# Raw Bass two-layer conditional recurrence kernel: GpSimd accumulate stream unrolled, and the Vector engine's per-unit step reworked for two-entry orders

A Trainium2 kernel in raw Bass, reviewed for correctness before it was run.

## The reference

~~~python
import numpy as np
import jax
import jax.numpy as jnp
def _softmax(x, axis=-1):
    return jax.nn.softmax(x, axis=axis)
def _gelu(x):
    return jax.nn.gelu(x, approximate=True)
def _silu(x):
    return jax.nn.silu(x)
def _sigmoid(x):
    return jax.nn.sigmoid(x)
def _layernorm(x, axis=-1, eps=1e-05):
    m = jnp.mean(x, axis=axis, keepdims=True)
    v = jnp.var(x, axis=axis, keepdims=True)
    return (x - m) / jnp.sqrt(v + eps)
def _scatter_add(tgt, idx, src, axis=0):
    return tgt.at[idx].add(src)
def _segment_sum(src, seg, n):
    return jax.ops.segment_sum(src, seg, n)
kernel_name = 'mk_cond_resid_d2_seqx_r2_7f5997'
def setup_inputs(seed: int=0):
    np.random.seed(seed)
    _w = jnp.asarray
    def _rec_inputs():
        import jax
        import jax.numpy as jnp
        _rk = jax.random.key(seed)
        x = -0.000125 + 0.9999 * jax.random.normal(jax.random.fold_in(_rk, 1), (8, 512, 512), jnp.float32)
        _lenS = 512 - jax.random.randint(jax.random.fold_in(_rk, 7), (8,), 0, max(1, 512 // 4) + 1, jnp.int32)
        _lenS2 = 512 - jax.random.randint(jax.random.fold_in(_rk, 8), (8,), 0, max(1, 512 // 4) + 1, jnp.int32)
        cond_1024 = 0.00513981 + 1.0024 * jax.random.normal(jax.random.fold_in(_rk, 11), (8, 512), jnp.float32)
        return (x, cond_1024)
    x, cond_1024 = _rec_inputs()
    def _L0_cond_setup():
        import jax, jax.numpy as jnp
        import numpy as np
        IN_FEATURES = 512
        OUT_FEATURES = 512
        BATCH = 32
        SEQ = 512
        EPS = 1e-08
        key = jax.random.key(seed)
        k1, k2, k3 = jax.random.split(key, 3)
        Efou = jax.random.normal(k1, (BATCH, SEQ, IN_FEATURES), dtype=jnp.float32)
        y = jax.random.normal(k2, (BATCH, IN_FEATURES), dtype=jnp.float32)
        weight = jax.random.normal(k3, (IN_FEATURES, OUT_FEATURES), dtype=jnp.float32)
        return {'Efou': Efou, 'y': y, 'weight': weight}
    _L0_cond_all = _L0_cond_setup()
    _L0_cond_in = {k: v for k, v in _L0_cond_all.items() if k in ('weight',)}
    del _L0_cond_all
    def _L1_cond_setup():
        import jax, jax.numpy as jnp
        import numpy as np
        EPS = 1e-08
        key = jax.random.key(seed)
        ks = jax.random.split(key, 8)
        B, S, D, H = (8, 1024, 512, 512)
        scale = 1.0 / np.sqrt(D)
        return {'input_seq': jax.random.normal(ks[0], (B, S, D), dtype=jnp.float32), 'initial_hidden': jax.random.normal(ks[1], (B, H), dtype=jnp.float32), 'W_f': jax.random.normal(ks[2], (H, D), dtype=jnp.float32) * scale, 'b_f': jnp.zeros((H,), dtype=jnp.float32), 'W_i': jax.random.normal(ks[3], (H, D), dtype=jnp.float32) * scale, 'b_i': jnp.zeros((H,), dtype=jnp.float32), 'W_h': jax.random.normal(ks[4], (H, D), dtype=jnp.float32) * scale, 'b_h': jnp.zeros((H,), dtype=jnp.float32)}
    _L1_cond_all = _L1_cond_setup()
    _L1_cond_in = {k: v for k, v in _L1_cond_all.items() if k in ('W_f', 'b_f', 'W_i', 'b_i', 'W_h', 'b_h')}
    del _L1_cond_all
    return {'x': x, 'cond_1024': cond_1024, 'L0_cond_weight': _L0_cond_in['weight'], 'L1_cond_W_f': _L1_cond_in['W_f'], 'L1_cond_b_f': _L1_cond_in['b_f'], 'L1_cond_W_i': _L1_cond_in['W_i'], 'L1_cond_b_i': _L1_cond_in['b_i'], 'L1_cond_W_h': _L1_cond_in['W_h'], 'L1_cond_b_h': _L1_cond_in['b_h']}
def reference(x, cond_1024, L0_cond_weight, L1_cond_W_f, L1_cond_b_f, L1_cond_W_i, L1_cond_b_i, L1_cond_W_h, L1_cond_b_h):
    import jax
    import jax.numpy as jnp
    def _L0_cond_ref(Efou, y, weight):
        import jax, jax.numpy as jnp
        import numpy as np
        IN_FEATURES = 512
        OUT_FEATURES = 512
        BATCH = 32
        SEQ = 512
        EPS = 1e-08
        scale = 1.0 / np.sqrt(np.float32(weight.shape[0]))
        ys = y * scale
        d = jax.lax.rsqrt(jnp.einsum('bi,io->bo', ys * ys, weight * weight) + EPS)
        out = jnp.einsum('bsi,io->bso', Efou * ys[:, None, :], weight) * d[:, None, :]
        return out
    def _L1_cond_ref(input_seq, initial_hidden, W_f, b_f, W_i, b_i, W_h, b_h):
        import jax, jax.numpy as jnp
        import numpy as np
        EPS = 1e-08
        forget_gate = jax.nn.sigmoid(jnp.einsum('bsd,hd->bsh', input_seq, W_f) + b_f)
        input_gate = jax.nn.sigmoid(jnp.einsum('bsd,hd->bsh', input_seq, W_i) + b_i)
        gate_sum = forget_gate + input_gate + EPS
        forget_norm = forget_gate / gate_sum
        input_norm = input_gate / gate_sum
        candidate = jnp.einsum('bsd,hd->bsh', input_seq, W_h) + b_h
        new_info = input_norm * candidate
        log_ret = jnp.log(forget_norm + EPS)
        log_cumprod = jnp.cumsum(log_ret, axis=1)
        B, _, H = log_cumprod.shape
        padded = jnp.concatenate([jnp.zeros((B, 1, H), dtype=log_cumprod.dtype), log_cumprod], axis=1)
        scaling = jnp.exp(log_cumprod[:, -1:, :] - padded[:, :-1, :])
        hidden = jnp.cumsum(scaling * new_info, axis=1)
        hidden = hidden + jnp.exp(log_cumprod) * initial_hidden[:, None, :]
        return hidden
    x = x + _L0_cond_ref(x, cond_1024, L0_cond_weight)
    x = x + _L1_cond_ref(x, cond_1024, L1_cond_W_f, L1_cond_b_f, L1_cond_W_i, L1_cond_b_i, L1_cond_W_h, L1_cond_b_h)
    return x
_drawn_inputs = setup_inputs
def setup_inputs(seed=0):
    import zlib
    import numpy as np
    out = dict(_drawn_inputs(seed))
    spreads = {'L1_cond_b_f': (0.0, 0.8), 'L1_cond_b_i': (0.0, 0.8), 'L1_cond_b_h': (0.0, 0.8)}
    factors = {'L1_cond_W_f': 6.228, 'L1_cond_W_i': 7.557, 'L1_cond_W_h': 4.47}
    for name, (base, spread) in spreads.items():
        noise = np.random.default_rng([zlib.crc32(name.encode()), seed]).standard_normal(out[name].shape)
        drawn = base * np.exp(spread * noise) if base else spread * noise
        out[name] = jnp.asarray(drawn.astype(out[name].dtype))
    for name, factor in factors.items():
        out[name] = (out[name] * factor).astype(out[name].dtype)
    return out
~~~

## The kernel before

This version deadlocked:

~~~text
DeadlockException: Deadlock detected!
simulate(): machine quiescent with 19 timeline(s) still parked — deadlock:
  core 0 I-1518: parked on SemWait { wait: SyncWait { sync_type: semaphore, id: 140, ant_name: Some("gsum_done"), wait_mode: sem_ge_imm, wait_value: Some(30), wait_reg: None }, receive_overhead_ns: 8 }
  core 0 I-1520: parked on DeviceAcquire { device: Engine { engine: Activation, component: WAIT_STAGE }, role: OTHER, parts: DeviceParts { mask: 65535, mode: 0 } }
  core 0 I-1522: parked on DeviceAcquire { device: Engine { engine: Activation, component: WAIT_STAGE }, role: OTHER, parts: DeviceParts { mask: 65535, mode: 0 } }
  core 0 I-157: parked on SemWait { wait: SyncWait { sync_type: semaphore, id: 158, ant_name: Some("tail_out_done"), wait_mode: sem_ge_imm, wait_value: Some(1), wait_reg: None }, receive_overhead_ns: 0 }
  core 0 I-2033: parked on SemWait { wait: SyncWait { sync_type: semaphore, id: 143, ant_name: Some("seed_done"), wait_mode: sem_ge_imm, wait_value: Some(15), wait_reg: None }, receive_overhead_ns: 7 }
  core 0 I-2035: parked on DeviceAcquire { device: Engine { engine: DVE, component: WAIT_STAGE }, role: OTHER, parts: DeviceParts { mask: 65535, mode: 0 } }
  core 0 I-2037: parked on DeviceAcquire { device: Engine { engine: DVE, component: WAIT_STAGE }, role: OTHER, parts: DeviceParts { mask: 65535, mode: 0 } }
[cut]
~~~

~~~python
from contextlib import ExitStack
import numpy as np
import concourse.bass as bass
from concourse import mybir
F32 = mybir.dt.float32
F32R = mybir.dt.float32r
ALU = mybir.AluOpType
ACT = mybir.ActivationFunctionType
P = 128
B, S, D = 8, 512, 512
KT = D // P
TU = 2
UNITS = B * KT // TU
GATES = 3
LAYER_EPS = 1e-8
GATE_EPS = 1e-8
Y_SCALE = float(np.float32(1.0) / np.sqrt(np.float32(D)))
LN_EXP_SET = "natural_log_exp_and_others"
def build(nc, x_d, y_d, bias_d, w_d, out_d):
    with ExitStack() as ctx:
        def sbuf(name, shape, dt=F32):
            return ctx.enter_context(nc.sbuf_tensor(name, shape, dt))
        def bank(name):
            return ctx.enter_context(nc.psum_tensor(name, [P, S], F32))
        def sem(name):
            return ctx.enter_context(nc.semaphore(name))
        w_hi = [sbuf(f"w_hi{m}", [P, KT, D], F32R) for m in range(1 + GATES)]
        w_lo = [sbuf(f"w_lo{m}", [P, KT, D], F32R) for m in range(1 + GATES)]
        y = sbuf("y", [P, KT, B])
        bias = sbuf("bias", [P, GATES, KT])
        ys = sbuf("ys", [P, KT, B])
        ys_sq = sbuf("ys_sq", [P, KT, B])
        ys_sq_parts = sbuf("ys_sq_parts", [P, KT, 2, B], F32R)
        demod_sum = sbuf("demod_sum", [P, KT, B])
        demod_root = sbuf("demod_root", [P, KT, B])
        demod_seed = sbuf("demod_seed", [P, KT, B])
        demod = sbuf("demod", [P, KT, B])
        x_in = [sbuf(f"x_in{p}", [P, KT, S]) for p in range(2)]
        xs_hi = [sbuf(f"xs_hi{p}", [P, KT, S], F32R) for p in range(2)]
        xs_lo = [sbuf(f"xs_lo{p}", [P, KT, S], F32R) for p in range(2)]
        x1 = [sbuf(f"x1_{p}", [P, KT, S]) for p in range(2)]
        x1_hi = [sbuf(f"x1_hi{p}", [P, KT, S], F32R) for p in range(2)]
        x1_lo = [sbuf(f"x1_lo{p}", [P, KT, S], F32R) for p in range(2)]
        work = sbuf("work", [P, 2, 5, TU, S])
        forget = [work[:, p, 0] for p in range(2)]
        value = [work[:, p, 1] for p in range(2)]
        gsum = [work[:, p, 2] for p in range(2)]
        seed = [work[:, p, 3] for p in range(2)]
        ret = [work[:, p, 4] for p in range(2)]
        even, odd = (work[:, p, 0:4].rearrange("p a t s -> p (a t) s") for p in range(2))
        stage = [x1[0][:], even[:, 0:KT], even[:, KT:2 * KT], odd[:, 0:KT]]
        w0_sq, w0_sq_hi, w0_sq_lo = x1[1], x1_hi[1], x1_lo[1]
        layer0_ps = [bank(f"layer0_ps{i}") for i in range(2)]
        gate_ps = [[bank(f"gate_ps{g}_{i}") for i in range(2)] for g in range(GATES)]
        demod_ps = gate_ps[2][0]
        early_ps = {(0, 0): layer0_ps[0], (0, 1): layer0_ps[1], (0, 2): gate_ps[0][0],
                    (0, 3): gate_ps[1][0], (1, 0): gate_ps[0][1], (1, 1): gate_ps[1][1]}
        late_cand_ps = [gate_ps[2][0], gate_ps[2][1], layer0_ps[0], layer0_ps[1]]
        y_loaded = sem("y_loaded")
        bias_loaded = sem("bias_loaded")
        w0_loaded = [sem(f"w0_loaded{kt}") for kt in range(KT)]
        w_loaded = [sem(f"w_loaded{m}") for m in range(1 + GATES)]
        x0_loaded = [sem(f"x0_loaded{kt}") for kt in range(KT)]
        x_loaded = [sem(f"x_loaded{p}") for p in range(2)]
        out_stored = [sem(f"out_stored{p}") for p in range(2)]
        tail_stored = sem("tail_stored")
        ys_done = sem("ys_done")
        w0_hi_done = sem("w0_hi_done")
        w0_lo_done = sem("w0_lo_done")
        w0_sq_done = sem("w0_sq_done")
        w0_sq_lo_done = sem("w0_sq_lo_done")
        demod_mm = sem("demod_mm")
        demod_step = sem("demod_step")
        root_done = sem("root_done")
        w_hi_done = sem("w_hi_done")
        w_lo_done = sem("w_lo_done")
        xs_hi_done = sem("xs_hi_done")
        xs_lo_done = sem("xs_lo_done")
        layer0_mm = sem("layer0_mm")
        x1_done = sem("x1_done")
        x1_hi_done = sem("x1_hi_done")
        x1_lo_done = sem("x1_lo_done")
        gate_mm = [sem(f"gate_mm{g}") for g in range(GATES)]
        sig_f_done = sem("sig_f_done")
        sig_i_done = sem("sig_i_done")
        gsum_done = sem("gsum_done")
        cand_done = sem("cand_done")
        ln_done = sem("ln_done")
        seed_done = sem("seed_done")
        newton_done = sem("newton_done")
        recip_done = sem("recip_done")
        fnorm_done = sem("fnorm_done")
        info_done = sem("info_done")
        ret_done = sem("ret_done")
        suffix_done = sem("suffix_done")
        scaled_done = sem("scaled_done")
        prefix_done = sem("prefix_done")
        cumsum_done = sem("cumsum_done")
        prefix_added = sem("prefix_added")
        cumsum_added = sem("cumsum_added")
        tail_scale_done = sem("tail_scale_done")
        tail_scaled_done = sem("tail_scaled_done")
        tail_cumsum_done = sem("tail_cumsum_done")
        tail_out_done = sem("tail_out_done")
        UNIT_ORDER = [[("gates", 0), ("layer0", 0), ("gates", 1), ("layer0", 1)],
                      [("gates", 2), ("layer0", 2), ("layer0", 3), ("gates", 3)]]
        FIRST_ORDER = [[("gates", 0), ("gates", 1)], UNIT_ORDER[1]]
        TAIL_ORDER = [[("gates", 0), ("gates", 1)], [("gates", 2), ("gates", 3)]]
        LAST = B - 1
        block = ctx.enter_context(nc.Block())
        @block.sync
        def _(sp):
            def reload_x(b, q):
                sp.wait_ge(x1_done, KT * (b - 2) + KT)
                sp.dma_start(x_in[q][:], x_d[b]).then_inc(x_loaded[q], 16)
            def store(u, b, q, h):
                sp.wait_ge(cumsum_added, 16 * (u + 1))
                sp.dma_start(out_d[b, :, TU * h:TU * h + TU, :],
                             x1[q][:, TU * h:TU * h + TU, :]).then_inc(out_stored[h], 16)
            for kt in range(KT):
                sp.dma_start(stage[0][:, kt, :], w_d[0, :, kt, :]).then_inc(w0_loaded[kt], 16)
            sp.dma_start(x_in[1][:], x_d[1]).then_inc(x_loaded[1], 16)
            for m in (1, 2, 3):
                sp.dma_start(stage[m], w_d[m]).then_inc(w_loaded[m], 16)
            sp.dma_start(bias[:], bias_d).then_inc(bias_loaded, 16)
            reload_x(2, 0)
            with sp.Fori(0, 2) as j:
                for q in range(2):
                    for h in range(2):
                        store(4 * j + 2 * q + h, 2 * j + q, q, h)
                    reload_x(2 * j + 3 + q, 1 - q)
            for b in range(4, LAST):
                for h in range(2):
                    store(2 * b + h, b, b % 2, h)
                if b == 4:
                    reload_x(7, 1)
            for ht in range(KT):
                sp.wait_ge(tail_out_done, ht + 1)
                sp.dma_start(out_d[LAST, :, ht, :], x1[LAST % 2][:, ht, :]).then_inc(tail_stored, 16)
            for h in range(2):
                sp.wait_ge(out_stored[h], 16 * LAST)
            sp.wait_ge(tail_stored, 16 * KT)
        @block.gpsimd
        def _(pool):
            def add(addend, done, u, q, h):
                pool.dma_start(x1[q][:, TU * h:TU * h + TU, :], addend, accum_op=ALU.add)\
                    .then_inc(done, 16)
            def hidden(u, q, h):
                pool.wait_ge(prefix_done, TU * u + TU)
                add(ret[h], prefix_added, u, q, h)
                pool.wait_ge(cumsum_done, TU * u + TU)
                pool.wait_ge(prefix_added, 16 * (u + 1))
                add(value[h], cumsum_added, u, q, h)
            with pool.Fori(0, 3) as j:
                for k in range(4):
                    hidden(4 * j + k, k // 2, k % 2)
            for k in range(2):
                hidden(12 + k, 0, k)
            for k in range(2):
                pool.wait_ge(prefix_done, TU * (14 + k) + TU)
                add(ret[k], prefix_added, 14 + k, 1, k)
        @block.tensor
        def _(pe):
            def product(ps, m, ht, kt, x_hi, x_lo):
                cols = slice(ht * P, ht * P + P)
                pe.matmul(ps[:], w_hi[m][:, kt, cols], x_hi[:, kt, :], start=kt == 0, stop=False)
                pe.matmul(ps[:], w_lo[m][:, kt, cols], x_hi[:, kt, :], start=False, stop=False)
                return pe.matmul(ps[:], w_hi[m][:, kt, cols], x_lo[:, kt, :], start=False,
                                 stop=kt == KT - 1)
            def layer0(b, q, ht, ps=None):
                n = KT * b + ht
                if ps is None:
                    ps = layer0_ps[ht % 2]
                    pe.wait_ge(x1_done, n - 1)
                for kt in range(KT):
                    if ht == 0:
                        pe.wait_ge(xs_lo_done, KT * b + kt + 1)
                    last = product(ps, 0, ht, kt, xs_hi[q], xs_lo[q])
                last.then_inc(layer0_mm, 1)
            def gate(g, b, q, ht, ps):
                for kt in range(KT):
                    if ht == 0 and g == 0:
                        pe.wait_ge(x1_lo_done, KT * b + kt + 1)
                    last = product(ps, 1 + g, ht, kt, x1_hi[q], x1_lo[q])
                last.then_inc(gate_mm[g], 1)
            def bank_read(g, n):
                pe.wait_ge((sig_f_done, sig_i_done, cand_done)[g], n - 1)
            def gates(b, q, ht, first):
                for g in range(GATES):
                    if first and ht == 0:
                        pe.wait_ge(w_lo_done, 1 + g)
                    if first and ht < 2:
                        pe.wait_ge(x1_done, KT + 2 * ht)
                    else:
                        bank_read(g, KT * b + ht)
                    gate(g, b, q, ht, gate_ps[g][ht % 2])
            def phase(b, q, order=UNIT_ORDER, first=False):
                for h in range(2):
                    for what, ht in order[h]:
                        if what == "gates":
                            gates(b, q, ht, first)
                        else:
                            layer0(b + 1, 1 - q, ht)
            for kt in range(KT):
                pe.wait_ge(w0_lo_done, kt + 1)
                pe.wait_ge(xs_lo_done, kt + 1)
                for ht in range(KT):
                    last = product(early_ps[0, ht], 0, ht, kt, xs_hi[0], xs_lo[0])
                    if kt == KT - 1:
                        last.then_inc(layer0_mm, 1)
            pe.wait_ge(ys_done, 4)
            pe.wait_ge(w0_sq_lo_done, 1)
            for ht in range(KT):
                cols = slice(ht * P, ht * P + P)
                c = 2 * B * ht
                for kt in range(KT):
                    pe.matmul(demod_ps[:, c:c + 2 * B], w0_sq_hi[:, kt, cols],
                              ys_sq_parts[:, kt].rearrange("p a b -> p (a b)"), start=kt == 0, stop=False)
                    last = pe.matmul(demod_ps[:, c:c + B], w0_sq_lo[:, kt, cols],
                                     ys_sq_parts[:, kt, 0, :], start=False, stop=kt == KT - 1)
            last.then_inc(demod_mm, 1)
            for ht in range(2):
                layer0(1, 1, ht, early_ps[1, ht])
            phase(0, 0, FIRST_ORDER, first=True)
            with pe.Fori(0, 3) as j:
                phase(2 * j + 1, 1)
                phase(2 * j + 2, 0)
            for ht in range(KT):
                for g in range(2):
                    bank_read(g, KT * LAST + ht)
                    gate(g, LAST, LAST % 2, ht, gate_ps[g][ht % 2])
            for ht in range(KT):
                if ht < 2:
                    bank_read(2, KT * LAST + ht)
                gate(2, LAST, LAST % 2, ht, late_cand_ps[ht])
        @block.scalar
        def _(act):
            def split_x_tile(b, q, kt):
                act.activation(xs_hi[q][:, kt, :], x_in[q][:, kt, :], ACT.Copy,
                               scale=ys[:, kt, bass.ds(b, 1)]).then_inc(xs_hi_done, 1)
            def split_x1(b, q, ht):
                act.wait_ge(x1_done, KT * b + ht + 1)
                act.activation(x1_hi[q][:, ht, :], x1[q][:, ht, :], ACT.Copy).then_inc(x1_hi_done, 1)
            def split_w(m):
                act.wait_ge(w_loaded[m], 16)
                act.activation(w_hi[m][:], stage[m], ACT.Copy).then_inc(w_hi_done, 1)
            def sigmoids(b, ht, v):
                n = KT * b + ht
                for g, (dst, done) in enumerate(((forget[v], sig_f_done), (value[v], sig_i_done))):
                    act.wait_ge(gate_mm[g], n + 1)
                    act.activation(dst[:, ht % TU, :], gate_ps[g][ht % 2][:], ACT.Sigmoid,
                                   bias=bias[:, g, ht:ht + 1]).then_inc(done, 1)
            def recip_seed(u, v):
                act.preload_act_table_set(LN_EXP_SET)
                act.wait_ge(gsum_done, TU * u + TU)
                act.activation(seed[v], gsum[v], ACT.Ln).then_inc(ln_done, 1)
                act.wait_ge(ln_done, u + 1)
                act.activation(seed[v], seed[v], ACT.Exp, scale=-1.0).then_inc(seed_done, 1)
            def retention(u, v):
                act.wait_ge(fnorm_done, u + 1)
                act.activation(ret[v], forget[v], ACT.Copy, bias=GATE_EPS).then_inc(ret_done, 1)
            def step(u, b, q, h, split=None, order=UNIT_ORDER, has_layer0=True, free=True):
                v = 1 - h
                if split is not None:
                    sb, sq, loads = split
                    act.wait_ge(x_loaded[sq], 16 * loads)
                    act.wait_ge(layer0_mm, KT * (sb - 2) + KT)
                    for kt in range(KT):
                        split_x_tile(sb, sq, kt)
                recip_seed(u, v)
                if free:
                    act.wait_ge(cumsum_added, 16 * u)
                for k, (what, ht) in enumerate(order[h]):
                    if what == "gates":
                        sigmoids(b, ht, h)
                    elif has_layer0:
                        split_x1(b + 1, 1 - q, ht)
                    if k == 0:
                        retention(u, v)
            act.dma_start(y[:], y_d).then_inc(y_loaded, 16)
            for kt in range(KT):
                act.dma_start(x_in[0][:, kt, :], x_d[0, :, kt, :]).then_inc(x0_loaded[kt], 16)
            act.preload_act_table_set("sqrt_and_others")
            for kt in range(KT):
                act.wait_ge(w0_loaded[kt], 16)
                act.activation(w_hi[0][:, kt, :], stage[0][:, kt, :], ACT.Copy).then_inc(w0_hi_done, 1)
                if kt == 0:
                    act.wait_ge(ys_done, 1)
                act.wait_ge(x0_loaded[kt], 16)
                split_x_tile(0, 0, kt)
            act.activation(w0_sq[:], stage[0], ACT.Square).then_inc(w0_sq_done, 1)
            act.wait_ge(w0_sq_done, 1)
            act.activation(w0_sq_hi[:], w0_sq[:], ACT.Copy).then_inc(w0_sq_done, 1)
            act.wait_ge(x_loaded[1], 16)
            for kt in range(KT):
                split_x_tile(1, 1, kt)
            split_w(1)
            act.wait_ge(demod_step, 2)
            act.activation(demod_root[:], demod_sum[:], ACT.Sqrt).then_inc(root_done, 1)
            split_w(2)
            for ht in range(KT):
                split_x1(0, 0, ht)
            split_w(3)
            for ht in range(2):
                split_x1(1, 1, ht)
            act.wait_ge(bias_loaded, 16)
            for ht in range(2):
                sigmoids(0, ht, 0)
            step(0, 0, 0, 1, free=False)
            with act.Fori(0, 3) as j:
                for k in range(1, 5):
                    front = k + 1
                    q = (k - 1) // 2
                    split = (2 * j + q + 2, q, j + 1 + q) if k % 2 else None
                    step(4 * j + k, 2 * j + front // 2, front // 2 % 2, front % 2, split)
            for u in (13, 14):
                step(u, LAST, 1, u - 13, order=TAIL_ORDER, has_layer0=False)
            recip_seed(15, 1)
            retention(15, 1)
        @block.vector
        def _(dve):
            def split_x_tile(b, q, kt):
                dve.wait_ge(xs_hi_done, KT * b + kt + 1)
                dve.scalar_tensor_tensor(xs_lo[q][:, kt, :], x_in[q][:, kt, :],
                                         ys[:, kt, bass.ds(b, 1)], xs_hi[q][:, kt, :].bitcast(F32),
                                         ALU.mult, ALU.subtract).then_inc(xs_lo_done, 1)
            def split_w(m):
                dve.wait_ge(w_hi_done, m)
                dve.tensor_tensor(w_lo[m][:], stage[m], w_hi[m][:].bitcast(F32), ALU.subtract)\
                    .then_inc(w_lo_done, 1)
            def residual0(b, q, ht, ps=None):
                dve.wait_ge(layer0_mm, KT * b + ht + 1)
                dve.scalar_tensor_tensor(x1[q][:, ht, :], (ps or layer0_ps[ht % 2])[:],
                                         demod[:, ht, bass.ds(b, 1)], x_in[q][:, ht, :],
                                         ALU.mult, ALU.add).then_inc(x1_done, 1)
            def split_x1(b, q, ht):
                dve.wait_ge(x1_hi_done, KT * b + ht + 1)
                dve.tensor_tensor(x1_lo[q][:, ht, :], x1[q][:, ht, :], x1_hi[q][:, ht, :].bitcast(F32),
                                  ALU.subtract).then_inc(x1_lo_done, 1)
            def gate_sum(b, ht, v):
                t = ht % TU
                dve.wait_ge(sig_i_done, KT * b + ht + 1)
                dve.scalar_tensor_tensor(gsum[v][:, t, :], forget[v][:, t, :], GATE_EPS,
                                         value[v][:, t, :], ALU.add, ALU.add).then_inc(gsum_done, 1)
            def candidate(b, ht, v, ps):
                t = ht % TU
                dve.wait_ge(gate_mm[2], KT * b + ht + 1)
                dve.wait_ge(gsum_done, KT * b + ht + 1)
                dve.scalar_tensor_tensor(value[v][:, t, :], ps[:], bias[:, 2, ht:ht + 1],
                                         value[v][:, t, :], ALU.add, ALU.mult).then_inc(cand_done, 1)
            def norms(u, v):
                dve.wait_ge(seed_done, u + 1)
                dve.scalar_tensor_tensor(gsum[v], gsum[v], -1.0, seed[v], ALU.mult, ALU.mult)\
                    .then_inc(newton_done, 1)
                dve.wait_ge(newton_done, u + 1)
                dve.scalar_tensor_tensor(gsum[v], gsum[v], 2.0, seed[v], ALU.add, ALU.mult)\
                    .then_inc(recip_done, 1)
                dve.wait_ge(recip_done, u + 1)
                dve.tensor_tensor(forget[v], forget[v], gsum[v], ALU.mult).then_inc(fnorm_done, 1)
            def new_info(u, v):
                dve.wait_ge(cand_done, TU * u + TU)
                dve.tensor_tensor(value[v], value[v], gsum[v], ALU.mult).then_inc(info_done, 1)
            def suffix_products(u, v):
                dve.wait_ge(ret_done, u + 1)
                for t in range(TU):
                    dve.tensor_tensor_scan(forget[v][:, t, ::-1], ret[v][:, t, ::-1],
                                           ret[v][:, t, ::-1], 1.0, ALU.mult, ALU.bypass)\
                        .then_inc(suffix_done, 1)
            def scaled_info(u, v):
                dve.wait_ge(info_done, u + 1)
                dve.wait_ge(suffix_done, TU * u + TU)
                dve.tensor_tensor(value[v], value[v], forget[v], ALU.mult).then_inc(scaled_done, 1)
            def prefix_products(u, v, b):
                dve.wait_ge(suffix_done, TU * u + TU)
                for t in range(TU):
                    dve.tensor_tensor_scan(ret[v][:, t, :], ret[v][:, t, :], ret[v][:, t, :],
                                           y[:, TU * v + t, bass.ds(b, 1)], ALU.mult, ALU.bypass)\
                        .then_inc(prefix_done, 1)
            def cumsum(v, t, done):
                dve.tensor_tensor_scan(value[v][:, t, :], value[v][:, t, :], value[v][:, t, :], 0.0,
                                       ALU.add, ALU.bypass).then_inc(done, 1)
            def step(u, b, q, h, bu, split=None, stored=None, order=UNIT_ORDER):
                v = 1 - h
                if split is not None:
                    for kt in range(KT):
                        split_x_tile(*split, kt)
                norms(u, v)
                new_info(u, v)
                def gate_tile(ht):
                    gate_sum(b, ht, h)
                    if b is not LAST:
                        candidate(b, ht, h, gate_ps[2][ht % 2])
                front = order[h]
                gate_tile(front[0][1])
                suffix_products(u, v)
                if b is not LAST:
                    if stored is not None:
                        dve.wait_ge(out_stored[h], 16 * stored)
                    residual0(b + 1, 1 - q, front[1][1])
                scaled_info(u, v)
                if b is not LAST:
                    split_x1(b + 1, 1 - q, front[1][1])
                prefix_products(u, v, bu)
                if front[2:3] == [("layer0", 3)]:
                    residual0(b + 1, 1 - q, 3)
                dve.wait_ge(scaled_done, u + 1)
                for t in range(TU):
                    cumsum(v, t, cumsum_done)
                for what, ht in front[2:]:
                    if what == "gates":
                        gate_tile(ht)
                    else:
                        if ht != 3:
                            residual0(b + 1, 1 - q, ht)
                        split_x1(b + 1, 1 - q, ht)
            dve.wait_ge(y_loaded, 16)
            dve.tensor_scalar(ys[:], y[:], Y_SCALE, None, ALU.mult).then_inc(ys_done, 1)
            dve.wait_ge(ys_done, 1)
            dve.tensor_tensor(ys_sq[:], ys[:], ys[:], ALU.mult).then_inc(ys_done, 1)
            dve.wait_ge(ys_done, 2)
            dve.tensor_copy(ys_sq_parts[:, :, 0, :], ys_sq[:]).then_inc(ys_done, 1)
            dve.wait_ge(ys_done, 3)
            dve.tensor_tensor(ys_sq_parts[:, :, 1, :], ys_sq[:], ys_sq_parts[:, :, 0, :].bitcast(F32),
                              ALU.subtract).then_inc(ys_done, 1)
            for kt in range(KT):
                dve.wait_ge(w0_hi_done, kt + 1)
                dve.tensor_tensor(w_lo[0][:, kt, :], stage[0][:, kt, :], w_hi[0][:, kt, :].bitcast(F32),
                                  ALU.subtract).then_inc(w0_lo_done, 1)
                split_x_tile(0, 0, kt)
            dve.wait_ge(w0_sq_done, 2)
            dve.tensor_tensor(w0_sq_lo[:], w0_sq[:], w0_sq_hi[:].bitcast(F32), ALU.subtract)\
                .then_inc(w0_sq_lo_done, 1)
            for kt in range(KT):
                split_x_tile(1, 1, kt)
            sums = demod_ps[:, 0:2 * B * KT].rearrange("p (k a b) -> p k a b", a=2, b=B)
            total, root, inverse, d = demod_sum[:], demod_root[:], demod_seed[:], demod[:]
            dve.wait_ge(demod_mm, 1)
            dve.tensor_scalar(total, sums[:, :, 0, :], LAYER_EPS, None, ALU.add).then_inc(demod_step, 1)
            dve.wait_ge(demod_step, 1)
            dve.tensor_tensor(total, sums[:, :, 1, :], total, ALU.add).then_inc(demod_step, 1)
            dve.wait_ge(root_done, 1)
            dve.reciprocal(inverse, root).then_inc(demod_step, 1)
            dve.wait_ge(demod_step, 3)
            dve.tensor_tensor(d, total, inverse, ALU.mult).then_inc(demod_step, 1)
            dve.wait_ge(demod_step, 4)
            dve.tensor_tensor(d, d, inverse, ALU.mult).then_inc(demod_step, 1)
            dve.wait_ge(demod_step, 5)
            dve.tensor_scalar(d, d, -0.5, 1.5, ALU.mult, ALU.add).then_inc(demod_step, 1)
            dve.wait_ge(demod_step, 6)
            dve.tensor_tensor(d, d, inverse, ALU.mult).then_inc(demod_step, 1)
            dve.wait_ge(demod_step, 7)
            for ht in range(KT):
                residual0(0, 0, ht, early_ps[0, ht])
                if ht:
                    split_x1(0, 0, ht - 1)
            split_x1(0, 0, KT - 1)
            split_w(1)
            split_w(2)
            for ht in range(2):
                residual0(1, 1, ht, early_ps[1, ht])
            split_w(3)
            for ht in range(2):
                split_x1(1, 1, ht)
            dve.wait_ge(bias_loaded, 16)
            for ht in range(2):
                gate_sum(0, ht, 0)
                candidate(0, ht, 0, gate_ps[2][ht % 2])
            step(0, 0, 0, 1, 0, order=FIRST_ORDER)
            with dve.Fori(0, 3) as j:
                for k in range(1, 5):
                    front = k + 1
                    split = (2 * j + (k - 1) // 2 + 2, (k - 1) // 2) if k % 2 else None
                    step(4 * j + k, 2 * j + front // 2, front // 2 % 2, front % 2, 2 * j + k // 2,
                         split, 2 * j + (k - 1) // 2 + 1)
            step(13, LAST, 1, 0, LAST - 1, order=TAIL_ORDER)
            for u, v in ((14, 0), (15, 1)):
                norms(u, v)
                if u == 14:
                    for ht in (2, 3):
                        gate_sum(LAST, ht, 1)
                suffix_products(u, v)
                prefix_products(u, v, LAST)
                dve.wait_ge(suffix_done, TU * u + TU)
                dve.tensor_tensor(gsum[v], gsum[v], forget[v], ALU.mult).then_inc(tail_scale_done, 1)
            for ht in range(KT):
                v, t = divmod(ht, TU)
                part = value[v][:, t, :]
                candidate(LAST, ht, v, late_cand_ps[ht])
                dve.wait_ge(tail_scale_done, v + 1)
                dve.wait_ge(cand_done, KT * LAST + ht + 1)
                dve.tensor_tensor(part, part, gsum[v][:, t, :], ALU.mult).then_inc(tail_scaled_done, 1)
                dve.wait_ge(tail_scaled_done, ht + 1)
                cumsum(v, t, tail_cumsum_done)
                dve.wait_ge(tail_cumsum_done, ht + 1)
                dve.wait_ge(prefix_added, 16 * (2 * LAST + v + 1))
                dve.tensor_tensor(x1[1][:, ht, :], x1[1][:, ht, :], part, ALU.add)\
                    .then_inc(tail_out_done, 1)
def kernel(x, cond_1024, L0_cond_weight, L1_cond_W_f, L1_cond_b_f, L1_cond_W_i, L1_cond_b_i,
           L1_cond_W_h, L1_cond_b_h):
    import concourse.bacc as bacc
    from concourse.bass_utils import run_bass_kernel_spmd
    def tiled(a):
        return np.asarray(a).reshape(KT, P, -1).transpose(1, 0, 2)
    arrays = {
        "x": np.ascontiguousarray(np.asarray(x).reshape(B, S, KT, P).transpose(0, 3, 2, 1)),
        "y": np.ascontiguousarray(tiled(np.asarray(cond_1024).T)),
        "bias": np.ascontiguousarray(np.stack(
            [np.asarray(v).reshape(KT, P).T for v in (L1_cond_b_f, L1_cond_b_i, L1_cond_b_h)], axis=1)),
        "w": np.ascontiguousarray(np.stack(
            [tiled(L0_cond_weight)] + [tiled(np.asarray(w).T) for w in (L1_cond_W_f, L1_cond_W_i, L1_cond_W_h)])),
    }
    nc = bacc.Bacc("TRN2", target_bir_lowering=False, num_devices=1)
    aps = {n: nc.dram_tensor("in_" + n, a.shape, F32, kind="ExternalInput").ap() for n, a in arrays.items()}
    out = nc.dram_tensor("out", (B, P, KT, S), F32, kind="ExternalOutput").ap()
    build(nc, aps["x"], aps["y"], aps["bias"], aps["w"], out)
    r = run_bass_kernel_spmd(nc, [{"in_" + n: a for n, a in arrays.items()}], core_ids=[0])
    return np.ascontiguousarray(r.results[0]["out"].transpose(0, 3, 2, 1)).reshape(B, S, D)
~~~

## The change

The kernel fuses a demodulated linear layer and a gated linear recurrence, both with residuals, over sixteen two-tile units pipelined across five engines with hand-placed semaphores. The change lets the Vector step process every remaining entry when the front order holds only two gate tiles, so unit 14 gets both of its gate sums. It also writes the GpSimd accumulate DMAs for units 0 to 13 as a plain Python loop instead of a runtime loop plus a remainder. Units 14 and 15 keep a dedicated tail that computes candidates late and adds them to the output on the Vector engine.

~~~diff
--- before.py
+++ after.py
@@ -150,13 +150,10 @@
                 add(ret[h], prefix_added, u, q, h)
                 pool.wait_ge(cumsum_done, TU * u + TU)
                 pool.wait_ge(prefix_added, 16 * (u + 1))
                 add(value[h], cumsum_added, u, q, h)
-            with pool.Fori(0, 3) as j:
-                for k in range(4):
-                    hidden(4 * j + k, k // 2, k % 2)
-            for k in range(2):
-                hidden(12 + k, 0, k)
+            for u in range(UNITS - 2):
+                hidden(u, u // 2 % 2, u % 2)
             for k in range(2):
                 pool.wait_ge(prefix_done, TU * (14 + k) + TU)
                 add(ret[k], prefix_added, 14 + k, 1, k)
         @block.tensor
@@ -405,9 +402,9 @@
                     residual0(b + 1, 1 - q, 3)
                 dve.wait_ge(scaled_done, u + 1)
                 for t in range(TU):
                     cumsum(v, t, cumsum_done)
-                for what, ht in front[2:]:
+                for what, ht in front[1:] if len(front) == 2 else front[2:]:
                     if what == "gates":
                         gate_tile(ht)
                     else:
                         if ht != 3:
~~~

## The check

The check is the build for the chip, then a run in the instruction-level simulator with its race detector on. The run must end, and the outputs must be finite and agree with the reference within bounds. The ways it can end:

A. it passes
B. a data race: two accesses to the same memory (SBUF, PSUM or DRAM) that nothing orders, a PSUM bank conflict among them
C. a semaphore race: a wait that different increments can meet, or an increment or clear that is not ordered with a wait and can change what the wait sees
D. deadlock or hang: instructions wait on each other for ever, whether the build finds the cycle, the simulator stops, or the run times out
E. NaN or inf turns up in an output or on the way
F. wrong values: finite, but they differ from the reference by more than the check allows
G. a read of memory that was never written or still holds another tile's data, or an access out of bounds
H. the build refuses the kernel: no space, an operand or instruction that the hardware rules do not allow, or a check of the builder such as low-precision accumulation
I. the chip stops the program with an error

## The review, before the run

**The old deadlock.** Scalar waited for `gsum_done` 30. `TAIL_ORDER[0]` has two entries, so `front[2:]` was empty and `gate_tile(1)` never ran in step 13. Now `front[1:] if len(front) == 2` runs it. Steps 0 to 12 use four-entry orders and are unchanged. `gsum_done` reaches 30 in step 13, and the tail's `gate_sum(LAST, ht, 1)` takes it to 32.

**Tail progress.**
- Scalar step 14 needs `cumsum_added` 224. The 14 `hidden` calls supply 14·16 = 224, and the cumsums of unit 13 come before `gate_tile(1)`.
- `retention(14)` needs `fnorm_done` 15, which precedes the Vector waits for `sig_i_done` 31 and 32.
- `seed_done` reaches 16, `ret_done` 16 and `prefix_done` 32.
- `gate_mm[2]` reaches 32, and the bank waits `cand_done` 27 and 28 are already met.
- No cycle found.

**Unrolled GpSimd stream.** `u // 2 % 2` and `u % 2` give the same buffers as `k // 2` and `k % 2` for units 0 to 13.

**PSUM.** There are eight banks. `late_cand_ps[2]` and `[3]` reuse the layer-0 banks with no direct wait. The PE has already waited for `x1_lo_done` 32, which follows the last `residual0` on Vector. Safe.

**SBUF reuse.**
- `value[h]` and `ret[v]` are guarded by `act.wait_ge(cumsum_added, 16 * u)`.
- `x1` is guarded by `out_stored[h]` with the right batch count in all four loop positions.
- `x_in` is guarded by `x1_done`, and `xs_hi`/`xs_lo` by `layer0_mm`.
- The staging aliases are consumed before `work` is overwritten.

**DMA semaphores with several transfers.** A wait below the final total is sound only if the next transfer on that semaphore starts after the previous one has landed, when the transfers are waited for one at a time, as in the waits below the total here.
- `cumsum_added`: unit u+1 cannot be issued until Scalar has seen `16 * (u + 1)`, because `retention(u+1)` gates the scans. Safe.
- `out_stored[h]`: the next store of a half follows a Vector wait on the previous one. Safe.
- `x_loaded[p]`: the next load follows `x1_done`, which follows the split that waited. Safe.
- `tail_stored`: only the full 64 is awaited.
- `prefix_added`, units 0 to 13: GpSimd itself waits `16 * (u + 1)`. Safe.
- `prefix_added`, units 14 and 15: not closed.

**The doubtful place.** The GpSimd tail waits only for `prefix_done` 30, issues `add(ret[0], prefix_added, ...)`, waits for `prefix_done` 32, and issues `add(ret[1], prefix_added, ...)`. Nothing waits for `prefix_added` 240 in between.

`prefix_done` 32 comes from Vector's scans of unit 15. Those depend on `ret_done` 16 and `fnorm_done` 16, and neither depends on the unit 14 DMA landing. Both transfers may therefore be in flight with the count at 224.

Vector then executes `dve.wait_ge(prefix_added, 16 * (2 * LAST + v + 1))`, which is 240 for v = 0. Eight increments from each transfer also make 240, while unit 14's half of `x1[1]` is only partly accumulated. The Trainium skill's page "DMA: Bandwidth & Descriptors" says a DMA's 16 increments come from independently finishing engines, and that two in-flight DMAs on one semaphore make such a wait unsound; sharing a queue does not order completion.

In simulated time unit 14 probably lands first, since roughly eight Vector operations separate the two issues. The values would then be right, but the ordering is not enforced. The earlier run stopped before this code.

**Numerics.** The split products keep three terms. The demodulation Newton step is right. The gate denominator stays at or above about 1e-8. Suffix and prefix scans match the reference's log-space form, and the prefix seed is the unscaled `y`. Tail scaling is candidate × input gate × reciprocal × suffix, as in the main path.

**Build.** No new kind of instruction; about 201 KiB of SBUF per partition.

Least trust: the two tail `prefix_added` transfers and the wait for 240.

Chances: A 36%, B 6%, C 46%, D 3%, E 1%, F 5%, G 1%, H 1%, I 1%.

Forecast: C

## The result

The version failed with a semaphore race.

~~~text
SemaphoreRace: DVE (I-2075) waits for semaphore $153 prefix_added >= 240, which can be met by Pool (I-240) (incremented it to 240) and also by Pool (I-242) (incremented it to 256): on hardware the wait may pass after either.
~~~

## The repair

A later version passed the same check. Against the failing version:

~~~diff
--- before.py
+++ after.py
@@ -98,6 +98,7 @@
         cumsum_done = sem("cumsum_done")
         prefix_added = sem("prefix_added")
         cumsum_added = sem("cumsum_added")
+        tail_prefix_added = [sem(f"tail_prefix_added{h}") for h in range(2)]
         tail_scale_done = sem("tail_scale_done")
         tail_scaled_done = sem("tail_scaled_done")
         tail_cumsum_done = sem("tail_cumsum_done")
@@ -155,7 +156,7 @@
                 hidden(u, u // 2 % 2, u % 2)
             for k in range(2):
                 pool.wait_ge(prefix_done, TU * (14 + k) + TU)
-                add(ret[k], prefix_added, 14 + k, 1, k)
+                add(ret[k], tail_prefix_added[k], 14 + k, 1, k)
         @block.tensor
         def _(pe):
             def product(ps, m, ht, kt, x_hi, x_lo):
@@ -489,7 +490,7 @@
                 dve.wait_ge(tail_scaled_done, ht + 1)
                 cumsum(v, t, tail_cumsum_done)
                 dve.wait_ge(tail_cumsum_done, ht + 1)
-                dve.wait_ge(prefix_added, 16 * (2 * LAST + v + 1))
+                dve.wait_ge(tail_prefix_added[v], 16)
                 dve.tensor_tensor(x1[1][:, ht, :], x1[1][:, ht, :], part, ALU.add)\
                     .then_inc(tail_out_done, 1)
 def kernel(x, cond_1024, L0_cond_weight, L1_cond_W_f, L1_cond_b_f, L1_cond_W_i, L1_cond_b_i,
~~~

## Which parts matter

Each of these was run through the same check:

- only the part of the repair at lines 101 to 101 (from `tail_scale_done = sem("tail_scale_done")`) of the failing version: failed with a semaphore race, as before
- the repair without its part at lines 158 to 158 (from `add(ret[k], prefix_added, 14 + k, 1, k)`) of the failing version: deadlocked ("DeadlockException: Deadlock detected! / simulate(): machine quiescent with 6 timeline(s) still parked — deadlock: /   core 0 I-157: parked on SemWait { wait: SyncWait { sync_type: semaphore, id: 160, ant_name: Some("tail_out_done"), wait_mode: sem_ge_imm, wait_value: Some(1), wait_reg: None }, receive_overhead_ns: 0 }")
- the repair without its part at lines 492 to 492 (from `dve.wait_ge(prefix_added, 16 * (2 * LAST + v + 1))`) of the failing version: deadlocked ("DeadlockException: Deadlock detected! / simulate(): machine quiescent with 6 timeline(s) still parked — deadlock: /   core 0 I-157: parked on SemWait { wait: SyncWait { sync_type: semaphore, id: 160, ant_name: Some("tail_out_done"), wait_mode: sem_ge_imm, wait_value: Some(1), wait_reg: None }, receive_overhead_ns: 0 }")

## Why

**The fault.** Two accumulating DMAs increment one semaphore, nothing makes the first land before the second starts, and a wait asks for the count between them.

In the GpSimd block, the tail after `hidden` runs twice, for unit 14 and unit 15:

`pool.wait_ge(prefix_done, TU * (14 + k) + TU)`
`add(ret[k], prefix_added, 14 + k, 1, k)`

The waits are for `prefix_done` 30 and 32. Neither is a wait on `prefix_added`.

**The count.** Units 0 to 13 each add 16, so `prefix_added` stands at 14 · 16 = 224. Inside `hidden`, GpSimd waits for `16 * (u + 1)` after each of these transfers, so they cannot overlap. Unit 14's transfer takes the count to 240 and unit 15's takes it to 256.

**Why both can be in flight.** `prefix_done` 32 comes from the unit 15 scans in `prefix_products`. On Vector these stand before the final `for ht in range(KT)` loop. They need `ret_done` 16 and the steps behind it. None of those steps waits for `prefix_added` 240, so GpSimd may issue the second transfer while the first is unfinished.

The final Vector loop then runs `dve.wait_ge(prefix_added, 16 * (2 * LAST + v + 1))`. For v = 0 the value is 16 · 15 = 240. Unit 14's 16 increments meet it, but so does a mixture, such as eight from each transfer. The tool says that the wait can be met by I-240, which reached 240, and also by I-242, which reached 256. For v = 1 the wait is for 256, the final total, and is unambiguous.

**Relation to the change.** These tail lines are the same in the version before the change. That version stopped with Vector parked on `seed_done` 15, in `norms` of unit 14, which stands earlier in program order than the wait for 240. The `front[1:]` edit let the run go further. The unrolled GpSimd loop issues units 0 to 13 with the same buffers as the loop it replaced and does not cause the fault.

**The repair.** It has three parts that work together:
- The declaration of `tail_prefix_added` only supplies two semaphores. Alone, it failed with the same race.
- `add(ret[k], tail_prefix_added[k], 14 + k, 1, k)` gives each tail transfer its own semaphore. Without this line the kernel deadlocked: Vector's wait on `tail_prefix_added[v]` has no increment anywhere in the code, so `tail_out_done` stays at 0. Sync, which waits for 1 before its first tail store, stays parked.
- `dve.wait_ge(tail_prefix_added[v], 16)` waits for one transfer's whole count. Without this line the old wait for 240 remained while `prefix_added` stopped at 224, and Sync was again parked on `tail_out_done`.

This cures the fault. The first semaphore receives only unit 14's 16 increments, so a count of 16 can mean only that this transfer is complete.

A `pool.wait_ge(prefix_added, 240)` between the two tail transfers should also order them, as `hidden` does (not run).

**Not settled.** No output of the failing version was compared, so whether its values were right in simulated time is unknown. Both partial-repair deadlock messages print only one of their six parked timelines. Vector's place in them is read from the code.

## On a chip

It could do harm: the wait for 240 may pass on increments from both transfers, and Vector would then read and rewrite a half of `x1[1]` that unit 14's accumulate has not finished, so one of the two additions could be lost. This rests on the code and on the Trainium skill's page "DMA: Bandwidth & Descriptors", which reports stale data on trn2 when two in-flight DMAs share a semaphore and warns of other accesses beside an accumulating DMA. How often it would happen here is not shown; about eight Vector operations separate the two issues.

## The review in hindsight

The review named the fault and chose the right letter. The deciding step was its rule for DMA semaphores: "A wait below the final total is sound only if the next transfer on that semaphore starts after the previous one has landed, when the transfers are waited for one at a time". It applied this to each such semaphore in turn, closed units 0 to 13 of `prefix_added` with the wait inside `hidden`, and found no such line for units 14 and 15.

It then checked the one indirect route that could have ordered them. `prefix_done` 32 was traced back through `ret_done` 16 and `fnorm_done` 16, and neither depends on the first transfer. The sum 224 + 8 + 8 = 240 showed how the wait could pass early.

It also separated ordering from likely timing: unit 14 "probably lands first", yet it did not treat that as safety. It noted that the earlier run had stopped before this code, so the old deadlock said nothing about it.

## What to carry to other kernels

For each semaphore that several DMAs increment, list every wait below the final total and find the line that keeps the next DMA from starting until the previous one has landed. If there is none, give each transfer in flight its own semaphore and wait for its full 16. Check prologues and tails separately, since a tail that drops a wait from the main loop body also drops the ordering that wait gave. When a change removes a deadlock, review the code behind the old stopping point as code that no run has yet tested.
